# A change to a kernel

A Trainium2 kernel in Tile for eight cores. Each change is traced through the code before it is run; then its result is given, and at the end why.

## The inputs

From the reference program:

~~~python
kernel_name = 'mk_flamingo_gated_d1_seqx_r4_51d8a4'
~~~

The reference program's inputs, by name, type and shape, before any split over the cores:

~~~text
x: bfloat16 [16, 256, 256]
ctx_1024: bfloat16 [16, 256, 256]
g_xattn: bfloat16 [1]
g_ffn: bfloat16 [1]
L0_xattn_Wq: bfloat16 [256, 256]
L0_xattn_bq: bfloat16 [256]
L0_xattn_Wk: bfloat16 [256, 256]
L0_xattn_bk: bfloat16 [256]
L0_xattn_Wv: bfloat16 [256, 256]
L0_xattn_bv: bfloat16 [256]
L0_ffn_router_kernel_DE: bfloat16 [256, 8]
L0_ffn_kernel_gating_EDF: bfloat16 [8, 256, 512]
L0_ffn_kernel_up_EDF: bfloat16 [8, 256, 512]
L0_ffn_kernel_down_EFD: bfloat16 [8, 512, 256]
~~~

## The kernel

This version passes the check below. Lines that stand in the diff are not repeated here, as marked.

~~~python
import concourse.bass as bass
import concourse.tile as tile
from concourse import mybir
F32 = mybir.dt.float32
BF16 = mybir.dt.bfloat16
AF = mybir.ActivationFunctionType
OP = mybir.AluOpType
AX = mybir.AxisListType
PSUM = bass.MemoryType.PSUM
P = 128
D = 256
H = 16
HD = 16
E = 8
F = 512
C = 128
EPS = 1e-5
def input_shard_spec():
    ax = ("core_a", "core_b", "hbm")
    return {"x": (ax, None, None), "ctx_1024": (ax, None, None)}
def kernel(tc, ins, outs):
    nc = tc.nc
    x, ctx = ins["x"], ins["ctx_1024"]
    out = outs[0]
    from contextlib import ExitStack
    I32 = mybir.dt.int32
    U32 = mybir.dt.uint32
    F16 = mybir.dt.float16
    ET = mybir.EngineType
    with ExitStack() as st:
        const = st.enter_context(tc.tile_pool(name="const", bufs=1))
        wpool = st.enter_context(tc.tile_pool(name="wpool", bufs=1))
        act = st.enter_context(tc.tile_pool(name="act", bufs=1))
        work = st.enter_context(tc.tile_pool(name="work", bufs=2))
        ps_s = st.enter_context(tc.tile_pool(name="ps_s", bufs=2, space=PSUM))
        ps_o = st.enter_context(tc.tile_pool(name="ps_o", bufs=1, space=PSUM))
        ps_m = st.enter_context(tc.tile_pool(name="ps_m", bufs=2, space=PSUM))
        def ctile(pool, shape, dt, name):
            return pool.tile(shape, dt, name=name, tag=name)
        def wtile(shape, dt, name, bufs=2):
            return work.tile(shape, dt, name=name, tag=name, bufs=bufs)
        def psum_m(shape, dt):
            return ps_m.tile(shape, dt, name="pm", tag="m")
        def psum_s(shape, dt=F32):
            return ps_s.tile(shape, dt, name="sc", tag="sc")
        def psum_o(shape=(P, 2, 512)):
            return ps_o.tile(list(shape), F32, name="po", tag="po")
        xt = ctile(act, [P, 2, 2, D], BF16, "xt")
        ct = ctile(act, [P, 2, 2, D], BF16, "ct")
        brow = ctile(const, [2, H, 32], BF16, "brow")
        gt = ctile(const, [P, 2], BF16, "gt")
# ... lines 52 to 77 stand in the diff
            u_ = ctile(wpool, [P, 2, F], BF16, f"wu{e}")
            d_ = ctile(wpool, [P, 4, D], BF16, f"wd{e}")
            nc.sync.dma_start(out=g_[:], in_=ins["L0_ffn_kernel_gating_EDF"][e].rearrange("(k p) f -> p k f", p=P))
            nc.sync.dma_start(out=u_[:], in_=ins["L0_ffn_kernel_up_EDF"][e].rearrange("(k p) f -> p k f", p=P))
            nc.sync.dma_start(out=d_[:], in_=ins["L0_ffn_kernel_down_EFD"][e].rearrange("(k p) d -> p k d", p=P))
# ... lines 83 to 128 stand in the diff
                ev(out=dst[:, :, :, 0:HD], in_=pt[:].rearrange("p k (h i) -> p k h i", h=H))
        def xpose(src, b, dst, ev):
# ... lines 131 to 385 stand in the diff
            cc.remote_dma_broadcast_einops(every[:], mine[:].rearrange("p b j d -> p (b j d)"), remote_sem=recv,
                                           repeat="R p f -> S p R f")
            cc.wait_inc(recv, 16, acquire=[every[:]])
        ov = out.rearrange("(r b) (p j) d -> b p r (j d)", b=2, j=2)
        for b in range(2):
            nc.sync.dma_start(out=ov[b], in_=every[:].rearrange("p r (b f) -> b p r f", b=2)[b])
~~~

## The check

Each version is built for the chip and then run in the instruction-level simulator with its race detector on. The run must end, and the outputs must be finite and agree with the reference within bounds. A version can fail by a data race, a semaphore race, a deadlock, NaN or inf, wrong values, a read of memory that it has not written, or a refusal by the build. The simulator fills memory that was never written with NaN and refuses most reads of bytes that still belong to an earlier tile. Tile gives a tile its slot at its first write; tiles of one tag take their slots in the order in which the code first writes them, while other ready work may be reordered; a deadlock over slots is found when the kernel is built.

## Change 1, to the kernel above

~~~diff
--- before.py
+++ after.py
@@ -52,26 +52,64 @@
         bvb = ctile(const, [P, D], BF16, "bvb")
         wr = ctile(const, [P, 2, E], BF16, "wr")
         w_in = {n: ctile(wpool, [P, 2, D], BF16, "raw" + n) for n in ("Wk", "Wq", "Wv")}
-        nc.vector.memset(brow[:], 0.0)
-        def ldw(n):
-            nc.scalar.dma_start(out=w_in[n][:], in_=ins["L0_xattn_" + n].rearrange("(k p) d -> p k d", p=P))
+        wqp = ctile(wpool, [P, 2, H, 32], BF16, "wqp")
+        wkp = ctile(wpool, [P, 2, H, 32], BF16, "wkp")
+        wvT = ctile(wpool, [P, 2, D], BF16, "wvT")
+        ident = ctile(const, [P, P], BF16, "ident")
+        mhalf = ctile(const, [P, 2], F32, "mhalf")
+        va = ctile(act, [P, 2, 2, H, HD + 1], BF16, "va")
+        tg = ctile(const, [P, 2], F32, "tg")
+        dume = ctile(const, [P, 1], F32, "dume")
+        warm = ctile(const, [P, 512], BF16, "warm")
+        bqk = ctile(const, [P, 4, 2], F32, "bqk")
+        cT = ctile(act, [P, 2, 4, P], BF16, "cT")
+        xnT = ctile(act, [P, 2, 4, P], BF16, "xnT")
+        qT = ctile(act, [P, 2, 4, 2 * P], BF16, "qT")
+        kT = ctile(act, [P, 2, 4, 2 * P], BF16, "kT")
+        x1 = ctile(act, [P, 2, 2, D], F32, "x1")
+        mine = ctile(act, [P, 2, 2, D], BF16, "mine")
+        xb = ctile(act, [P, 2, 2, D], F32, "xb")
+        tbv = ctile(const, [P, D], F32, "tbv")
+        identf = ctile(const, [P, P], F32, "identf")
+        onesf = ctile(const, [P, P], F32, "onesf")
+        tri = ctile(const, [P, P], BF16, "tri")
+        ones = ctile(const, [P, P], BF16, "ones")
+        iotac = ctile(const, [P, C], BF16, "iotac")
+        iota8 = ctile(const, [P, E], F32, "iota8")
+        wrc = ctile(const, [P, 2, E], F32, "wrc")
+        wrf = ctile(const, [P, 2, E], F32, "wrf")
+        V, A, T, G = nc.vector, nc.scalar, nc.tensor, nc.gpsimd
+        MS = tc.manual_schedule(engines={ET.PE, ET.Activation, ET.DVE, ET.Pool, ET.SP})
+        MS.__enter__()
+        def ldw(eng, n):
+            eng.dma_start(out=w_in[n][:], in_=ins["L0_xattn_" + n].rearrange("(k p) d -> p k d", p=P))
         def ldx(b):
             nc.sync.dma_start(out=xt[:, b], in_=x[b].rearrange("(p j) d -> p j d", j=2))
         def ldc(b):
             nc.sync.dma_start(out=ct[:, b], in_=ctx[b].rearrange("(p j) d -> p j d", j=2))
+        V.memset(warm[:], 1.0)
+        V.memset(brow[:], 0.0)
+        V.memset(wkp[:], 0.0)
+        V.memset(wqp[:], 0.0)
+        V.memset(dume[:], 0.0)
         ldx(0)
-        ldw("Wk")
+        ldw(A, "Wk")
         ldc(0)
-        ldw("Wq")
+        ldw(A, "Wq")
+        G.memset(ident[:], 0.0)
+        G.affine_select(out=ident[:], in_=ident[:], compare_op=OP.not_equal, fill=1.0, base=0,
+                        pattern=[[-1, P]], channel_multiplier=1)
+        G.memset(mhalf[:], -0.5)
         nc.sync.dma_start(out=brow[0:1, :, 0:HD], in_=ins["L0_xattn_bq"].rearrange("(o h i) -> o h i", o=1, h=H))
         nc.sync.dma_start(out=brow[1:2, :, 0:HD], in_=ins["L0_xattn_bk"].rearrange("(o h i) -> o h i", o=1, h=H))
-        ldw("Wv")
+        A.activation(dume[:], dume[:], AF.Exp)
+        ldw(nc.sync, "Wv")
         nc.sync.dma_start(out=gt[:, 0:1], in_=ins["g_xattn"][:].partition_broadcast(P))
         ldx(1)
         ldc(1)
         nc.sync.dma_start(out=bvb[:], in_=ins["L0_xattn_bv"][:].partition_broadcast(P))
+        nc.sync.dma_start(out=wr[:], in_=ins["L0_ffn_router_kernel_DE"].rearrange("(k p) e -> p k e", p=P))
         nc.sync.dma_start(out=gt[:, 1:2], in_=ins["g_ffn"][:].partition_broadcast(P))
-        nc.sync.dma_start(out=wr[:], in_=ins["L0_ffn_router_kernel_DE"].rearrange("(k p) e -> p k e", p=P))
         wg, wu, wd = [], [], []
         for e in range(E):
             g_ = ctile(wpool, [P, 2, F], BF16, f"wg{e}")
@@ -83,46 +121,33 @@
             wg.append(g_)
             wu.append(u_)
             wd.append(d_)
-        wqp = ctile(wpool, [P, 2, H, 32], BF16, "wqp")
-        wkp = ctile(wpool, [P, 2, H, 32], BF16, "wkp")
-        wvT = ctile(wpool, [P, 2, D], BF16, "wvT")
-        nc.vector.memset(wkp[:], 0.0)
-        nc.vector.memset(wqp[:], 0.0)
-        dume = ctile(const, [P, 1], F32, "dume")
-        nc.vector.memset(dume[:], 0.0)
-        nc.scalar.activation(dume[:], dume[:], AF.Exp)
-        ident = ctile(const, [P, P], BF16, "ident")
-        nc.gpsimd.memset(ident[:], 0.0)
-        nc.gpsimd.affine_select(out=ident[:], in_=ident[:], compare_op=OP.not_equal, fill=1.0, base=0,
-                                pattern=[[-1, P]], channel_multiplier=1)
-        mhalf = ctile(const, [P, 2], F32, "mhalf")
-        nc.gpsimd.memset(mhalf[:], -0.5)
-        va = ctile(act, [P, 2, 2, H, HD + 1], BF16, "va")
-        nc.gpsimd.memset(va[:, :, :, :, HD:HD + 1], 1.0)
-        tg = ctile(const, [P, 2], F32, "tg")
-        def layernorm(srcs, tagp):
+        def vcopy(out, in_):
+            V.tensor_copy(out=out, in_=in_)
+        def acopy(out, in_):
+            A.copy(out=out, in_=in_)
+        def ln_stats(srcs, tagp):
             n = len(srcs)
             mv = wtile([P, n, 2], F32, "mv" + tagp)
             bs = wtile([P, n, 6], F32, "bs" + tagp)
             for i, s in enumerate(srcs):
-                nc.vector.bn_stats(out=bs[:, i], in_=s)
-                nc.vector.bn_aggr(out=mv[:, i, :], in_=bs[:, i])
+                V.bn_stats(out=bs[:, i], in_=s)
+            for i, s in enumerate(srcs):
+                V.bn_aggr(out=mv[:, i, :], in_=bs[:, i])
             ve = wtile([P, n], F32, "ve" + tagp)
-            nc.vector.tensor_scalar(out=ve[:], in0=mv[:, :, 1], scalar1=EPS, scalar2=None, op0=OP.add)
+            V.tensor_scalar(out=ve[:], in0=mv[:, :, 1], scalar1=EPS, scalar2=None, op0=OP.add)
             rs = wtile([P, n], F32, "rs" + tagp)
-            nc.gpsimd.tensor_tensor(out=rs[:], in0=ve[:], in1=mhalf[:, 0:n], op=OP.pow)
+            G.tensor_tensor(out=rs[:], in0=ve[:], in1=mhalf[:, 0:n], op=OP.pow)
             return mv, rs
-        bqk = ctile(const, [P, 4, 2], F32, "bqk")
-        cT = ctile(act, [P, 2, 4, P], BF16, "cT")
-        xnT = ctile(act, [P, 2, 4, P], BF16, "xnT")
-        qT = ctile(act, [P, 2, 4, 2 * P], BF16, "qT")
-        kT = ctile(act, [P, 2, 4, 2 * P], BF16, "kT")
+        def ln_apply(dst, srcs, mv, rs):
+            for j, s in enumerate(srcs):
+                V.tensor_scalar(out=dst[:, j], in0=s, scalar1=mv[:, j, 0:1], scalar2=rs[:, j:j + 1],
+                                op0=OP.subtract, op1=OP.mult)
         def w_transposes(n, dst, ev):
             pt = psum_m([P, 2, D], BF16)
             for dk in range(2):
                 for ek in range(2):
-                    nc.tensor.transpose(out=pt[:, dk, ek * P:(ek + 1) * P],
-                                        in_=w_in[n][:, ek, dk * P:(dk + 1) * P], identity=ident[:])
+                    T.transpose(out=pt[:, dk, ek * P:(ek + 1) * P], in_=w_in[n][:, ek, dk * P:(dk + 1) * P],
+                                identity=ident[:])
             if n == "Wv":
                 ev(out=dst[:], in_=pt[:])
             else:
@@ -131,255 +156,315 @@
             pt = psum_m([P, 2, 2, P], BF16)
             for j in range(2):
                 for dk in range(2):
-                    nc.tensor.transpose(out=pt[:, dk, j], in_=src[:, j, dk * P:(dk + 1) * P], identity=ident[:])
+                    T.transpose(out=pt[:, dk, j], in_=src[:, j, dk * P:(dk + 1) * P], identity=ident[:])
             ev(out=dst[:, :, 2 * b:2 * b + 2], in_=pt[:])
-        def proj(b, dst, wp, src, bi, alloc, ng, engs):
-            for g0 in range(0, 4, ng):
-                pp = alloc([P, ng, 2 * P], F32)
-                for gg in range(ng):
-                    g = g0 + gg
-                    for dk in range(2):
-                        nc.tensor.matmul(pp[:, gg], lhsT=wp[:, dk, 4 * g:4 * g + 4].rearrange("p h i -> p (h i)"),
-                                         rhs=src[:, dk, 2 * b:2 * b + 2].rearrange("p j t -> p (j t)"),
-                                         start=(dk == 0), stop=(dk == 1))
-                for gg in range(ng):
-                    g = g0 + gg
-                    if engs[g] == "v":
-                        nc.vector.tensor_scalar(out=dst[:, b, g], in0=pp[:, gg], scalar1=bqk[:, g, bi:bi + 1],
-                                                scalar2=None, op0=OP.add)
-                    else:
-                        nc.scalar.activation(dst[:, b, g], pp[:, gg], AF.Identity, bias=bqk[:, g, bi:bi + 1])
-        def ln1(b):
-            mv, rs = layernorm([xt[:, b, j] for j in range(2)], "1")
-            xn = wtile([P, 2, D], BF16, "xn")
-            for j in range(2):
-                nc.vector.tensor_scalar(out=xn[:, j], in0=xt[:, b, j], scalar1=mv[:, j, 0:1],
-                                        scalar2=rs[:, j:j + 1], op0=OP.subtract, op1=OP.mult)
-            return xn
+        def proj(b, dst, wp, src, bi, alloc, g0, ng, engs):
+            pp = alloc([P, ng, 2 * P], F32)
+            for gg in range(ng):
+                g = g0 + gg
+                for dk in range(2):
+                    T.matmul(pp[:, gg], lhsT=wp[:, dk, 4 * g:4 * g + 4].rearrange("p h i -> p (h i)"),
+                             rhs=src[:, dk, 2 * b:2 * b + 2].rearrange("p j t -> p (j t)"),
+                             start=(dk == 0), stop=(dk == 1))
+            for gg in range(ng):
+                g = g0 + gg
+                if engs[gg] == "v":
+                    V.tensor_scalar(out=dst[:, b, g], in0=pp[:, gg], scalar1=bqk[:, g, bi:bi + 1],
+                                    scalar2=None, op0=OP.add)
+                else:
+                    A.activation(dst[:, b, g], pp[:, gg], AF.Identity, bias=bqk[:, g, bi:bi + 1])
         def vproj(b):
             pv = psum_m([P, 2, D], F32)
             for j in range(2):
                 for dk in range(2):
-                    nc.tensor.matmul(pv[:, j], lhsT=cT[:, dk, 2 * b + j], rhs=wvT[:, dk],
-                                     start=(dk == 0), stop=(dk == 1))
-            nc.vector.tensor_scalar(out=va[:, b, :, :, 0:HD], in0=pv[:].rearrange("p j (h i) -> p j h i", h=H),
-                                    scalar1=tg[:, 0:1], scalar2=None, op0=OP.mult)
-        vcopy = nc.vector.tensor_copy
-        def acopy(out, in_):
-            nc.scalar.copy(out=out, in_=in_)
-        xn0 = ln1(0)
+                    T.matmul(pv[:, j], lhsT=cT[:, dk, 2 * b + j], rhs=wvT[:, dk], start=(dk == 0), stop=(dk == 1))
+            V.tensor_scalar(out=va[:, b, :, :, 0:HD], in0=pv[:].rearrange("p j (h i) -> p j h i", h=H),
+                            scalar1=tg[:, 0:1], scalar2=None, op0=OP.mult)
+        pwm_ = psum_s([P, 512])
+        for i in range(6):
+            T.matmul(pwm_[:], lhsT=warm[:, 0:P], rhs=warm[:], start=True, stop=True)
+        mv0, rs0 = ln_stats([xt[:, 0, j] for j in range(2)], "1")
         w_transposes("Wk", wkp, acopy)
         xpose(ct[:, 0], 0, cT, acopy)
-        w_transposes("Wq", wqp, vcopy)
+        w_transposes("Wq", wqp, acopy)
         pb = psum_m([P, 4, 2], BF16)
         for g in range(4):
-            nc.tensor.transpose(out=pb[:, g, :], in_=brow[:, 4 * g:4 * g + 4, :].rearrange("o h i -> o (h i)"),
-                                identity=ident[0:2, 0:2])
+            T.transpose(out=pb[:, g, :], in_=brow[:, 4 * g:4 * g + 4, :].rearrange("o h i -> o (h i)"),
+                        identity=ident[0:2, 0:2])
+        xn0 = wtile([P, 2, D], BF16, "xn")
+        ln_apply(xn0, [xt[:, 0, j] for j in range(2)], mv0, rs0)
         vcopy(out=bqk[:], in_=pb[:])
+        proj(0, kT, wkp, cT, 1, psum_s, 0, 4, "aaaa")
         xpose(xn0, 0, xnT, vcopy)
-        proj(0, kT, wkp, cT, 1, psum_s, 4, "svvv")
-        proj(0, qT, wqp, xnT, 0, psum_s, 4, "vsss")
+        proj(0, qT, wqp, xnT, 0, psum_s, 0, 4, "vvvv")
         w_transposes("Wv", wvT, vcopy)
-        nc.scalar.activation(tg[:, 0:1], gt[:, 0:1], AF.Tanh)
-        vproj(0)
-        x1 = ctile(act, [P, 2, 2, D], F32, "x1")
-        mine = ctile(act, [P, 2, 2, D], BF16, "mine")
-        xb = ctile(act, [P, 2, 2, D], F32, "xb")
-        def attention(b):
-            po = psum_o()
-            pov = po[:, :, 0:H * (HD + 1)].rearrange("p j (h i) -> p j h i", h=H)
-            for hp in range(8):
-                g, hh = divmod(hp * 2, 4)
-                sc = psum_s([P, 2, 2, 2 * P])
-                for kt in range(2):
-                    for i in range(2):
-                        r = 32 * (hh + i)
-                        nc.tensor.matmul(sc[:, i, kt], lhsT=kT[r:r + 32, b, g, kt * P:(kt + 1) * P],
-                                         rhs=qT[r:r + 32, b, g, :], start=True, stop=True)
-                pr = wtile([P, 2, 2, 2 * P], BF16, "pr", 3)
-                nc.scalar.activation(pr[:], sc[:], AF.Exp, scale=0.25)
+        G.memset(va[:, :, :, :, HD:HD + 1], 1.0)
+        G.tensor_copy(out=identf[:], in_=ident[:])
+        G.memset(onesf[:], 1.0 / D)
+        G.memset(tri[:], 1.0)
+        G.affine_select(out=tri[:], in_=tri[:], compare_op=OP.is_gt, fill=0.0, base=0,
+                        pattern=[[1, P]], channel_multiplier=-1)
+        G.affine_select(out=tri[:], in_=tri[:], compare_op=OP.not_equal, fill=512.0, base=0,
+                        pattern=[[-1, P]], channel_multiplier=1)
+        G.memset(ones[:], 1.0)
+        G.iota(iotac[:], pattern=[[1, C]], base=0, channel_multiplier=0, allow_small_or_imprecise_dtypes=True)
+        G.iota(iota8[:], pattern=[[1, E]], base=0, channel_multiplier=0, allow_small_or_imprecise_dtypes=True)
+        po = {}
+        def scores(b, hp):
+            g, hh = divmod(hp * 2, 4)
+            sc = psum_s([P, 2, 2, 2 * P])
+            for kt in range(2):
                 for i in range(2):
-                    h = hp * 2 + i
+                    r = 32 * (hh + i)
+                    T.matmul(sc[:, i, kt], lhsT=kT[r:r + 32, b, g, kt * P:(kt + 1) * P],
+                             rhs=qT[r:r + 32, b, g, :], start=True, stop=True)
+            pr = wtile([P, 2, 2, 2 * P], BF16, "pr", 3)
+            A.activation(pr[:], sc[:], AF.Exp, scale=0.25)
+            return pr
+        def av(b, hp, pr):
+            if hp == 0:
+                po[b] = psum_o()
+            pov = po[b][:, :, 0:H * (HD + 1)].rearrange("p j (h i) -> p j h i", h=H)
+            for i in range(2):
+                h = hp * 2 + i
+                for j in range(2):
+                    for kt in range(2):
+                        T.matmul(pov[:, j, h], lhsT=pr[:, i, kt, j * P:(j + 1) * P], rhs=va[:, b, kt, h],
+                                 start=(kt == 0), stop=(kt == 1))
+        def attn_out(b):
+            pov = po[b][:, :, 0:H * (HD + 1)].rearrange("p j (h i) -> p j h i", h=H)
+            rl = wtile([P, 2, H], F32, "rl")
+            V.reciprocal(out=rl[:], in_=pov[:, :, :, HD])
+            at = wtile([P, 2, H, HD], F32, "at")
+            V.tensor_tensor(out=at[:], in0=pov[:, :, :, 0:HD],
+                            in1=rl[:].unsqueeze(3).to_broadcast([P, 2, H, HD]), op=OP.mult)
+            V.tensor_tensor(out=x1[:, b], in0=at[:].rearrange("p j h i -> p j (h i)"), in1=xb[:, b], op=OP.add)
+        def route_steps(b, big):
+            R = {}
+            def s0():
+                ptf = psum_m([P, 2, 2, P], F32)
+                for j in range(2):
+                    for dk in range(2):
+                        T.transpose(out=ptf[:, dk, j], in_=x1[:, b, j, dk * P:(dk + 1) * P], identity=identf[:])
+                x1T = wtile([P, 2, 2, P], F32, "x1T")
+                big(out=x1T[:], in_=ptf[:])
+                R["x1T"] = x1T
+                R["mv"], R["rs"] = ln_stats([x1[:, b, j] for j in range(2)], "2")
+            def s1():
+                pl = psum_m([P, 2, E], F32)
+                for j in range(2):
+                    for dk in range(2):
+                        T.matmul(pl[:, j], lhsT=R["x1T"][:, dk, j], rhs=wrc[:, dk], start=(dk == 0), stop=(dk == 1))
+                lg = wtile([P, 2, E], F32, "lg")
+                vcopy(out=lg[:], in_=pl[:])
+                mx = wtile([P, 2, 8], F32, "mx")
+                ix = wtile([P, 2, 8], U32, "ix")
+                for j in range(2):
+                    V.max(out=mx[:, j], in_=lg[:, j])
+                for j in range(2):
+                    V.max_index(out=ix[:, j], in_max=mx[:, j], in_values=lg[:, j])
+                ixf = wtile([P, 2, 2], F32, "ixf")
+                vcopy(out=ixf[:], in_=ix[:, :, 0:2])
+                E12 = wtile([P, 2, 2, E], F32, "E12")
+                V.tensor_tensor(out=E12[:].rearrange("p j k e -> p (j k) e"),
+                                in0=iota8[:].unsqueeze(1).to_broadcast([P, 4, E]),
+                                in1=ixf[:].rearrange("p j k -> p (j k)").unsqueeze(2).to_broadcast([P, 4, E]),
+                                op=OP.is_equal)
+                m2 = wtile([P, 2, E], BF16, "m2")
+                V.tensor_tensor(out=m2[:], in0=E12[:, :, 0], in1=E12[:, :, 1], op=OP.add)
+                hi = wtile([P, 2, D], BF16, "hi")
+                ln_apply(hi, [x1[:, b, j] for j in range(2)], R["mv"], R["rs"])
+                zz = wtile([P, 2, 8], F32, "zz")
+                G.tensor_tensor(out=zz[:], in0=mx[:], in1=mx[:, :, 0:1].to_broadcast([P, 2, 8]), op=OP.subtract)
+                G.tensor_tensor(out=zz[:], in0=zz[:], in1=R["rs"][:].unsqueeze(2).to_broadcast([P, 2, 8]), op=OP.mult)
+                R.update(m2=m2, E12=E12, hi=hi, zz=zz)
+            def s2():
+                m2 = R["m2"]
+                pp = psum_m([P, 3, E], F32)
+                T.matmul(pp[:, 0], lhsT=tri[:], rhs=m2[:, 0], start=True, stop=True)
+                T.matmul(pp[:, 1], lhsT=ones[:], rhs=m2[:, 0], start=True, stop=False)
+                T.matmul(pp[:, 1], lhsT=tri[:], rhs=m2[:, 1], start=False, stop=True)
+                for j in range(2):
+                    T.matmul(pp[:, 2], lhsT=ones[:], rhs=m2[:, j], start=(j == 0), stop=(j == 1))
+                pos = wtile([P, 3, E], F32, "pos")
+                V.tensor_scalar(out=pos[:], in0=pp[:], scalar1=-512.0, scalar2=None, op0=OP.add)
+                nn = wtile([1, E], I32, "nn")
+                V.tensor_scalar(out=nn[:], in0=pos[0:1, 2], scalar1=512.0, scalar2=None, op0=OP.add)
+                S = wtile([P, 2, E, C], BF16, "S")
+                for e in range(E):
                     for j in range(2):
-                        for kt in range(2):
-                            nc.tensor.matmul(pov[:, j, h], lhsT=pr[:, i, kt, j * P:(j + 1) * P], rhs=va[:, b, kt, h],
-                                             start=(kt == 0), stop=(kt == 1))
-            rl = wtile([P, 2, H], F32, "rl")
-            nc.vector.reciprocal(out=rl[:], in_=pov[:, :, :, HD])
-            at = wtile([P, 2, H, HD], F32, "at")
-            nc.vector.tensor_tensor(out=at[:], in0=pov[:, :, :, 0:HD],
-                                    in1=rl[:].unsqueeze(3).to_broadcast([P, 2, H, HD]), op=OP.mult)
-            nc.vector.tensor_tensor(out=x1[:, b], in0=at[:].rearrange("p j h i -> p j (h i)"), in1=xb[:, b],
-                                    op=OP.add)
-        tbv = ctile(const, [P, D], F32, "tbv")
-        nc.gpsimd.tensor_scalar(out=tbv[:], in0=bvb[:], scalar1=tg[:, 0:1], scalar2=None, op0=OP.mult)
-        for b in range(2):
-            for j in range(2):
-                nc.gpsimd.tensor_tensor(out=xb[:, b, j], in0=xt[:, b, j], in1=tbv[:], op=OP.add)
-        attention(0)
-        xn1 = ln1(1)
-        xpose(ct[:, 1], 1, cT, vcopy)
-        xpose(xn1, 1, xnT, vcopy)
-        proj(1, kT, wkp, cT, 1, psum_m, 2, "vvvv")
-        proj(1, qT, wqp, xnT, 0, psum_m, 2, "vvvv")
-        vproj(1)
-        identf = ctile(const, [P, P], F32, "identf")
-        nc.gpsimd.tensor_copy(out=identf[:], in_=ident[:])
-        onesf = ctile(const, [P, P], F32, "onesf")
-        nc.gpsimd.memset(onesf[:], 1.0 / D)
-        tri = ctile(const, [P, P], BF16, "tri")
-        nc.gpsimd.memset(tri[:], 1.0)
-        nc.gpsimd.affine_select(out=tri[:], in_=tri[:], compare_op=OP.is_gt, fill=0.0, base=0,
-                                pattern=[[1, P]], channel_multiplier=-1)
-        nc.gpsimd.affine_select(out=tri[:], in_=tri[:], compare_op=OP.not_equal, fill=512.0, base=0,
-                                pattern=[[-1, P]], channel_multiplier=1)
-        ones = ctile(const, [P, P], BF16, "ones")
-        nc.gpsimd.memset(ones[:], 1.0)
-        iotac = ctile(const, [P, C], F16, "iotac")
-        nc.gpsimd.iota(iotac[:], pattern=[[1, C]], base=512, channel_multiplier=0,
-                       allow_small_or_imprecise_dtypes=True)
-        iota8 = ctile(const, [P, E], F32, "iota8")
-        nc.gpsimd.iota(iota8[:], pattern=[[1, E]], base=0, channel_multiplier=0,
-                       allow_small_or_imprecise_dtypes=True)
-        wrc = ctile(const, [P, 2, E], F32, "wrc")
-        wrf = ctile(const, [P, 2, E], F32, "wrf")
-        nc.gpsimd.tensor_copy(out=wrf[:], in_=wr[:])
-        pwm = psum_m([P, E], F32)
-        for dk in range(2):
-            nc.tensor.matmul(pwm[:], lhsT=onesf[:], rhs=wrf[:, dk], start=(dk == 0), stop=(dk == 1))
-        nc.vector.tensor_tensor(out=wrc[:], in0=wrf[:], in1=pwm[:].unsqueeze(1).to_broadcast([P, 2, E]),
-                                op=OP.subtract)
-        attention(1)
-        nc.scalar.activation(tg[:, 1:2], gt[:, 1:2], AF.Tanh)
-        def route(b):
-            R = {}
-            ptf = psum_m([P, 2, 2, P], F32)
-            for j in range(2):
-                for dk in range(2):
-                    nc.tensor.transpose(out=ptf[:, dk, j], in_=x1[:, b, j, dk * P:(dk + 1) * P], identity=identf[:])
-            x1T = wtile([P, 2, 2, P], F32, "x1T")
-            vcopy(out=x1T[:], in_=ptf[:])
-            pl = psum_m([P, 2, E], F32)
-            for j in range(2):
-                for dk in range(2):
-                    nc.tensor.matmul(pl[:, j], lhsT=x1T[:, dk, j], rhs=wrc[:, dk], start=(dk == 0), stop=(dk == 1))
-            mv, rs = layernorm([x1[:, b, j] for j in range(2)], "2")
-            lg = wtile([P, 2, E], F32, "lg")
-            vcopy(out=lg[:], in_=pl[:])
-            mx = wtile([P, 2, 8], F32, "mx")
-            ix = wtile([P, 2, 8], U32, "ix")
-            for j in range(2):
-                nc.vector.max(out=mx[:, j], in_=lg[:, j])
-                nc.vector.max_index(out=ix[:, j], in_max=mx[:, j], in_values=lg[:, j])
-            ixf = wtile([P, 2, 2], F32, "ixf")
-            vcopy(out=ixf[:], in_=ix[:, :, 0:2])
-            E12 = wtile([P, 2, 2, E], F32, "E12")
-            nc.vector.tensor_tensor(out=E12[:].rearrange("p j k e -> p (j k) e"),
-                                    in0=iota8[:].unsqueeze(1).to_broadcast([P, 4, E]),
-                                    in1=ixf[:].rearrange("p j k -> p (j k)").unsqueeze(2).to_broadcast([P, 4, E]),
-                                    op=OP.is_equal)
-            m2 = wtile([P, 2, E], BF16, "m2")
-            nc.vector.tensor_tensor(out=m2[:], in0=E12[:, :, 0], in1=E12[:, :, 1], op=OP.add)
-            pp = psum_m([P, 3, E], F32)
-            nc.tensor.matmul(pp[:, 0], lhsT=tri[:], rhs=m2[:, 0], start=True, stop=True)
-            nc.tensor.matmul(pp[:, 1], lhsT=ones[:], rhs=m2[:, 0], start=True, stop=False)
-            nc.tensor.matmul(pp[:, 1], lhsT=tri[:], rhs=m2[:, 1], start=False, stop=True)
-            for j in range(2):
-                nc.tensor.matmul(pp[:, 2], lhsT=ones[:], rhs=m2[:, j], start=(j == 0), stop=(j == 1))
-            pos = wtile([P, 3, E], F32, "pos")
-            vcopy(out=pos[:], in_=pp[:])
-            S = wtile([P, 2, E, C], BF16, "S")
-            for e in range(E):
-                for j in range(2):
-                    nc.vector.tensor_scalar(out=S[:, j, e], in0=iotac[:], scalar1=pos[:, j, e:e + 1], scalar2=None,
-                                            op0=OP.is_equal)
-            hi = wtile([P, 2, D], BF16, "hi")
-            for j in range(2):
-                nc.vector.tensor_scalar(out=hi[:, j], in0=x1[:, b, j], scalar1=mv[:, j, 0:1],
-                                        scalar2=rs[:, j:j + 1], op0=OP.subtract, op1=OP.mult)
-            zz = wtile([P, 2, 8], F32, "zz")
-            nc.gpsimd.tensor_tensor(out=zz[:], in0=mx[:], in1=mx[:, :, 0:1].to_broadcast([P, 2, 8]), op=OP.subtract)
-            nc.gpsimd.tensor_tensor(out=zz[:], in0=zz[:], in1=rs[:].unsqueeze(2).to_broadcast([P, 2, 8]), op=OP.mult)
-            tz = wtile([P, 2, 8], F32, "tz")
-            nc.scalar.activation(tz[:], zz[:], AF.Tanh, scale=0.5)
-            dn = wtile([P, 2, 8], F32, "dn")
-            nc.vector.tensor_scalar(out=dn[:], in0=tz[:], scalar1=-1.0, scalar2=1.0, op0=OP.mult, op1=OP.add)
-            nc.vector.reciprocal(out=dn[:], in_=dn[:])
-            es = wtile([P, 2, 8], F32, "es")
-            nc.vector.scalar_tensor_tensor(out=es[:], in0=tz[:], scalar=1.0, in1=dn[:], op0=OP.add, op1=OP.mult)
-            p1 = wtile([P, 2], F32, "p1")
-            nc.vector.tensor_reduce(out=p1[:], in_=es[:], axis=AX.X, op=OP.add)
-            nc.vector.reciprocal(out=p1[:], in_=p1[:])
-            dd = wtile([P, 2], F32, "dd")
-            nc.vector.scalar_tensor_tensor(out=dd[:], in0=es[:, :, 1], scalar=-1.0, in1=p1[:], op0=OP.add, op1=OP.mult)
-            th = wtile([P, 2], F32, "th")
-            nc.scalar.activation(th[:], dd[:], AF.Tanh, scale=-0.5)
-            w12 = wtile([P, 2, 2], F32, "w12")
-            nc.gpsimd.tensor_scalar(out=w12[:, :, 0], in0=th[:], scalar1=0.5, scalar2=0.5, op0=OP.mult, op1=OP.add)
-            nc.gpsimd.tensor_scalar(out=w12[:, :, 1], in0=th[:], scalar1=-0.5, scalar2=0.5, op0=OP.mult, op1=OP.add)
-            wa = wtile([P, 2, 2, E], F32, "wa")
-            nc.gpsimd.tensor_tensor(out=wa[:].rearrange("p j k e -> p (j k) e"),
-                                    in0=E12[:].rearrange("p j k e -> p (j k) e"),
-                                    in1=w12[:].rearrange("p j k -> p (j k)").unsqueeze(2).to_broadcast([P, 4, E]),
-                                    op=OP.mult)
-            wt = wtile([P, 2, E], BF16, "wt")
-            nc.gpsimd.tensor_tensor(out=wt[:], in0=wa[:, :, 0], in1=wa[:, :, 1], op=OP.add)
-            xg = wtile([P, 2, E, C], BF16, "xg")
-            for eg in range(2):
-                for m in range(2):
-                    pg = psum_m([P, 4, C], F32)
-                    for j in range(2):
-                        nc.tensor.matmul(pg[:].rearrange("p e c -> p (e c)"), lhsT=hi[:, j, m * P:(m + 1) * P],
-                                         rhs=S[:, j, 4 * eg:4 * eg + 4].rearrange("p e c -> p (e c)"),
-                                         start=(j == 0), stop=(j == 1))
-                    (vcopy if m == 0 else acopy)(out=xg[:, m, 4 * eg:4 * eg + 4], in_=pg[:])
+                        V.tensor_scalar(out=S[:, j, e], in0=iotac[:], scalar1=pos[:, j, e:e + 1], scalar2=None,
+                                        op0=OP.is_equal)
+                R.update(pos=pos, nn=nn, S=S)
+            def s3():
+                tz = wtile([P, 2, 8], F32, "tz")
+                A.activation(tz[:], R["zz"][:], AF.Tanh, scale=0.5)
+                dn = wtile([P, 2, 8], F32, "dn")
+                V.tensor_scalar(out=dn[:], in0=tz[:], scalar1=-1.0, scalar2=1.0, op0=OP.mult, op1=OP.add)
+                V.reciprocal(out=dn[:], in_=dn[:])
+                es = wtile([P, 2, 8], F32, "es")
+                V.scalar_tensor_tensor(out=es[:], in0=tz[:], scalar=1.0, in1=dn[:], op0=OP.add, op1=OP.mult)
+                p1 = wtile([P, 2], F32, "p1")
+                V.tensor_reduce(out=p1[:], in_=es[:], axis=AX.X, op=OP.add)
+                V.reciprocal(out=p1[:], in_=p1[:])
+                dd = wtile([P, 2], F32, "dd")
+                V.scalar_tensor_tensor(out=dd[:], in0=es[:, :, 1], scalar=-1.0, in1=p1[:], op0=OP.add, op1=OP.mult)
+                R["dd"] = dd
+            def s4():
+                th = wtile([P, 2], F32, "th")
+                A.activation(th[:], R["dd"][:], AF.Tanh, scale=-0.5)
+                w12 = wtile([P, 2, 2], F32, "w12")
+                G.tensor_scalar(out=w12[:, :, 0], in0=th[:], scalar1=0.5, scalar2=0.5, op0=OP.mult, op1=OP.add)
+                G.tensor_scalar(out=w12[:, :, 1], in0=th[:], scalar1=-0.5, scalar2=0.5, op0=OP.mult, op1=OP.add)
+                wa = wtile([P, 2, 2, E], F32, "wa")
+                G.tensor_tensor(out=wa[:].rearrange("p j k e -> p (j k) e"),
+                                in0=R["E12"][:].rearrange("p j k e -> p (j k) e"),
+                                in1=w12[:].rearrange("p j k -> p (j k)").unsqueeze(2).to_broadcast([P, 4, E]),
+                                op=OP.mult)
+                wt = wtile([P, 2, E], BF16, "wt")
+                G.tensor_tensor(out=wt[:], in0=wa[:, :, 0], in1=wa[:, :, 1], op=OP.add)
+                R["wt"] = wt
+            return R, [s0, s1, s2, s3, s4]
+        def gather(R, eg, evs):
+            if eg == 0:
+                R["xg"] = wtile([P, 2, E, C], BF16, "xg")
+            for m in range(2):
+                pg = psum_m([P, 4, C], F32)
+                for j in range(2):
+                    T.matmul(pg[:].rearrange("p e c -> p (e c)"), lhsT=R["hi"][:, j, m * P:(m + 1) * P],
+                             rhs=R["S"][:, j, 4 * eg:4 * eg + 4].rearrange("p e c -> p (e c)"),
+                             start=(j == 0), stop=(j == 1))
+                evs[m](out=R["xg"][:, m, 4 * eg:4 * eg + 4], in_=pg[:])
+        def slot_weights(R):
             pw = psum_m([P, E], F32)
             for e in range(E):
                 for j in range(2):
-                    nc.tensor.matmul(pw[:, e:e + 1], lhsT=S[:, j, e], rhs=wt[:, j, e:e + 1], start=(j == 0), stop=(j == 1))
-            wsl = wtile([P, E], F32, "wsl")
-            vcopy(out=wsl[:], in_=pw[:])
-            R.update(xg=xg, S=S, wsl=wsl, pos=pos)
-            return R
-        def scat_t(R):
-            ST = wtile([P, E, 2, P], BF16, "ST")
-            for eg in range(2):
-                pt = psum_m([P, 4, 2, P], BF16)
-                for ei in range(4):
-                    for j in range(2):
-                        nc.tensor.transpose(out=pt[:, ei, j], in_=R["S"][:, j, 4 * eg + ei], identity=ident[:])
-                (vcopy if eg else acopy)(out=ST[:, 4 * eg:4 * eg + 4], in_=pt[:])
-            R["ST"] = ST
-        def experts(b, R):
-            xg, wsl = R["xg"], R["wsl"]
-            ys = wtile([P, E, D], BF16, "ys")
-            for e in range(E):
-                pgu = psum_s([P, 2, 4, C])
-                for gu, w in ((0, wg), (1, wu)):
-                    for f in range(4):
-                        for dk in range(2):
-                            nc.tensor.matmul(pgu[:, gu, f], lhsT=w[e][:, dk, f * P:(f + 1) * P], rhs=xg[:, dk, e],
-                                             start=(dk == 0), stop=(dk == 1))
-                sg = wtile([P, 4, C], BF16, "sg", 3)
-                nc.scalar.activation(sg[:], pgu[:, 0], AF.Silu)
-                hT = wtile([P, 4, C], BF16, "hT", 3)
-                nc.vector.tensor_tensor(out=hT[:], in0=pgu[:, 1], in1=sg[:], op=OP.mult)
-                py = psum_m([P, D], F32)
+                    T.matmul(pw[:, e:e + 1], lhsT=R["S"][:, j, e], rhs=R["wt"][:, j, e:e + 1],
+                             start=(j == 0), stop=(j == 1))
+            R["wsl"] = wtile([P, E], F32, "wsl")
+            vcopy(out=R["wsl"][:], in_=pw[:])
+        def scat_t(R, eg, ev):
+            if eg == 0:
+                R["ST"] = wtile([P, E, 2, P], BF16, "ST")
+            pt = psum_m([P, 4, 2, P], BF16)
+            for ei in range(4):
+                for j in range(2):
+                    T.transpose(out=pt[:, ei, j], in_=R["S"][:, j, 4 * eg + ei], identity=ident[:])
+            ev(out=R["ST"][:, 4 * eg:4 * eg + 4], in_=pt[:])
+        def ffn_in(R, e):
+            pgu = psum_s([P, 2, 4, C])
+            for gu, w in ((0, wg), (1, wu)):
                 for f in range(4):
-                    nc.tensor.matmul(py[:], lhsT=hT[:, f], rhs=wd[e][:, f], start=(f == 0), stop=(f == 3))
-                nc.scalar.activation(ys[:, e], py[:], AF.Copy, scale=wsl[:, e:e + 1])
-            pf = psum_o()
+                    for dk in range(2):
+                        T.matmul(pgu[:, gu, f], lhsT=w[e][:, dk, f * P:(f + 1) * P], rhs=R["xg"][:, dk, e],
+                                 start=(dk == 0), stop=(dk == 1))
+            sg = wtile([P, 4, C], BF16, "sg", 3)
+            A.activation(sg[:], pgu[:, 0], AF.Silu)
+            hT = wtile([P, 4, C], BF16, "hT", 3)
+            V.tensor_tensor(out=hT[:], in0=pgu[:, 1], in1=sg[:], op=OP.mult)
+            return hT
+        def ffn_out(R, e, hT):
+            if e == 0:
+                R["ys"] = wtile([P, E, D], BF16, "ys")
+            py = psum_m([P, D], F32)
+            for f in range(4):
+                T.matmul(py[:], lhsT=hT[:, f], rhs=wd[e][:, f], start=(f == 0), stop=(f == 3))
+            A.activation(R["ys"][:, e], py[:], AF.Copy, scale=R["wsl"][:, e:e + 1])
+        def scatter(R, e):
+            if e == 0:
+                R["pf"] = psum_o()
             for j in range(2):
-                for e in range(E):
-                    nc.tensor.matmul(pf[:, j, 0:D], lhsT=R["ST"][:, e, j], rhs=ys[:, e], start=(e == 0), stop=(e == E - 1))
-                nc.vector.scalar_tensor_tensor(out=mine[:, b, j], in0=pf[:, j, 0:D], scalar=tg[:, 1:2], in1=x1[:, b, j],
-                                               op0=OP.mult, op1=OP.add)
-        R0 = route(0)
-        scat_t(R0)
-        R1 = route(1)
-        experts(0, R0)
-        scat_t(R1)
-        experts(1, R1)
+                T.matmul(R["pf"][:, j, 0:D], lhsT=R["ST"][:, e, j], rhs=R["ys"][:, e], start=(e == 0), stop=(e == E - 1))
+        def finish(b, R):
+            for j in range(2):
+                V.scalar_tensor_tensor(out=mine[:, b, j], in0=R["pf"][:, j, 0:D], scalar=tg[:, 1:2], in1=x1[:, b, j],
+                                       op0=OP.mult, op1=OP.add)
+        mv1 = {}
+        def b1_ln():
+            mv1["s"] = ln_stats([xt[:, 1, j] for j in range(2)], "1")
+        def b1_xn():
+            mv1["xn"] = wtile([P, 2, D], BF16, "xn")
+            ln_apply(mv1["xn"], [xt[:, 1, j] for j in range(2)], *mv1["s"])
+        def xb_prep():
+            G.tensor_scalar(out=tbv[:], in0=bvb[:], scalar1=tg[:, 0:1], scalar2=None, op0=OP.mult)
+            for b in range(2):
+                for j in range(2):
+                    G.tensor_tensor(out=xb[:, b, j], in0=xt[:, b, j], in1=tbv[:], op=OP.add)
+            G.tensor_copy(out=wrf[:], in_=wr[:])
+        def router_centre():
+            pwm = psum_m([P, E], F32)
+            for dk in range(2):
+                T.matmul(pwm[:], lhsT=onesf[:], rhs=wrf[:, dk], start=(dk == 0), stop=(dk == 1))
+            V.tensor_tensor(out=wrc[:], in0=wrf[:], in1=pwm[:].unsqueeze(1).to_broadcast([P, 2, E]), op=OP.subtract)
+        R0, r0 = route_steps(0, vcopy)
+        R1, r1 = route_steps(1, acopy)
+        def tanh0():
+            A.activation(tg[:, 0:1], gt[:, 0:1], AF.Tanh)
+        fill = {
+            0: [tanh0, lambda: vproj(0), b1_ln],
+            1: [xb_prep, lambda: xpose(ct[:, 1], 1, cT, vcopy)],
+            2: [b1_xn, lambda: proj(1, kT, wkp, cT, 1, psum_m, 0, 2, "vv")],
+            3: [lambda: xpose(mv1["xn"], 1, xnT, vcopy)],
+            4: [lambda: proj(1, kT, wkp, cT, 1, psum_m, 2, 2, "vv")],
+            5: [lambda: proj(1, qT, wqp, xnT, 0, psum_m, 0, 2, "vv")],
+            6: [lambda: proj(1, qT, wqp, xnT, 0, psum_m, 2, 2, "vv")],
+            7: [lambda: vproj(1)],
+            8: [router_centre],
+            9: [lambda: attn_out(0)],
+            10: [r0[0]],
+            11: [],
+            12: [r0[1]],
+            13: [],
+            14: [r0[2]],
+            15: [r0[3]],
+        }
+        prs = {}
+        N = 16
+        prs[0] = scores(0, 0)
+        for p in range(N):
+            if p + 1 < N:
+                prs[p + 1] = scores((p + 1) // 8, (p + 1) % 8)
+            if p == 0:
+                for f in fill[0]:
+                    f()
+            av(p // 8, p % 8, prs.pop(p))
+            if p > 0:
+                for f in fill[p]:
+                    f()
+        r0[4]()
+        A.activation(tg[:, 1:2], gt[:, 1:2], AF.Tanh)
+        gather(R0, 0, (vcopy, acopy))
+        attn_out(1)
+        gather(R0, 1, (vcopy, acopy))
+        r1[0]()
+        slot_weights(R0)
+        def moe(b, R, fill):
+            hs = {}
+            for s in range(E + 2):
+                if s < E:
+                    hs[s] = ffn_in(R, s)
+                for f in fill.get(s, ()):
+                    f()
+                if 0 <= s - 1 < E:
+                    ffn_out(R, s - 1, hs.pop(s - 1))
+                if 0 <= s - 2 < E:
+                    scatter(R, s - 2)
+            finish(b, R)
+        moe(0, R0, {
+            0: [lambda: scat_t(R0, 0, vcopy)],
+            1: [r1[1], lambda: scat_t(R0, 1, acopy)],
+            2: [],
+            3: [r1[2]],
+            4: [r1[3]],
+            5: [r1[4]],
+            6: [lambda: gather(R1, 0, (vcopy, acopy))],
+            7: [lambda: gather(R1, 1, (vcopy, acopy)), lambda: slot_weights(R1)],
+        })
+        moe(1, R1, {
+            0: [lambda: scat_t(R1, 0, vcopy)],
+            1: [lambda: scat_t(R1, 1, acopy)],
+        })
+        MS.__exit__(None, None, None)
         every = ctile(act, [P, 8, 1024], BF16, "every")
         with tc.collective(replica_groups=[list(range(8))], shared_outs=[every[:]], sems=1) as cc:
             (recv,) = cc.sems
~~~

### Trace

1. The diff in order.
 - Hunk 1: all `const`, `act` and `wpool` tiles are named early. A new `warm` tile ([P, 512] BF16, 1 KiB) appears, and `iotac` becomes BF16. `MS = tc.manual_schedule(engines={PE, Activation, DVE, Pool, SP})` is entered. The load of Wv moves to `nc.sync`, and the load of `wr` moves ahead of `gt[:, 1:2]`.
 - Hunk 2: `layernorm` splits into `ln_stats` (tags mv, bs, ve, rs) and `ln_apply`.
 - Hunk 3: `proj` takes `g0`; six warm-up matmuls use tag `sc`; the constants move; attention splits into `scores` (sc, pr), `av` (po) and `attn_out` (rl, at). The router becomes s0..s4, with `pos` shifted by -512 and a new tile `nn`. The experts become `ffn_in`, `ffn_out`, `scatter` and `finish`. A software pipeline with `fill` and `moe` drives them.
 - Tail: `MS.__exit__` comes before `every` is made.

2. PSUM space. `ps_s` holds two tiles of up to 4 KiB, so 4 banks. `ps_o` holds one [P, 2, 512] F32 tile, 2 banks. `ps_m` holds two tiles of up to 2 KiB, 2 banks. The sum is 8 banks, the whole of PSUM. The new `pwm_` is [P, 512] F32, 2 KiB, within tag `sc`. It fits with nothing to spare, so `po` has exactly one slot.

3. Warm-up. Does `T.matmul(pwm_[:], lhsT=warm[:, 0:P], rhs=warm[:], ...)` read unwritten bytes? `V.memset(warm[:], 1.0)` stands earlier and covers all 512 columns. `pwm_` has no reader and its last access is the sixth matmul, so its slot frees. The next `sc` tiles are the two `proj` tiles, each evacuated at once.

4. Router arithmetic. `tri` has 512 on its diagonal, so a chosen token gets 512 + rank and any other gets a value below 512. With `scalar2=None, op0=OP.add` and -512.0, a chosen token holds its rank and the others are negative. `iotac` now runs 0..127, and every integer there is exact in BF16. The old form compared 512..639 with 512 + rank, so the match set is the same. `nn` adds 512 back to `pos[0:1, 2]` and is read by nothing printed. No wrong value arises here.

5. Names and writers. `tg[:, 0:1]` is written by `tanh0` in `fill[0]`, ahead of `vproj(0)` and `xb_prep`. The ones column of `va` is set by `G.memset` before the pipeline. `xb` is written at p = 1 and read at p = 9. `wrf` is written in `xb_prep` and read by `router_centre` at p = 8; `wrc` is used by `r0[1]` at p = 12. `identf` is written before `r0[0]` at p = 10. Each producer comes first.

6. Engines and operands. The GpSimd operations touch `ve`, `mhalf`, `xb`, `zz`, `th`, `wa`, the constants and other tiles, all in SBUF; none names a PSUM tile. VectorE operations with a PSUM input, such as `in0=pgu[:, 1], in1=sg[:]` for `hT`, have any other tensor input in SBUF. No operand is refused on this ground.

7. Accumulation across the split `scatter`. For e = 0..7 the two groups `R["pf"][:, j, 0:D]`, j = 0 and 1, are open together. Does the start flag of j = 1 clear the bits of j = 0? Each j is 512 F32, that is 2 KiB and one bank. The Trainium skill's PSUM page gives the clear as one bank by the written quadrants, so the two groups do not meet. Closed by the shape `(P, 2, 512)`.

8. Slots of the `work` tags. `pr` has 3 slots; `prs` holds pr(p) and pr(p + 1), two at a time. `hT` and `sg` have 3, with at most two live. The router tags have 2 slots and two batches. `xn` and `mv1` serve two uses. Tag `m` is written and evacuated within each function. None needs a slot whose last reader stands later.

9. Tag `po`, one slot. The first trips: p = 0 issues `scores(0, 1)`, then `fill[0]`, then `av(0, 0, ...)`, which executes `po[0] = psum_o()`. Trips 1..7 are `scores(p + 1)`, `av(p)`, `fill[p]`, all accumulating into po[0]. Its readers are in `attn_out(0)`: the reciprocal of `pov[:, :, :, HD]` and the multiply from `pov[:, :, :, 0:HD]`.

10. Trip p = 8. `scores(1, 1)` comes first, then `av(1, 0, ...)`: `if hp == 0: po[b] = psum_o()`, with b = 1, and at once `T.matmul(pov[:, j, h], ...)` makes its first write. The only slot still belongs to po[0]. Who has read po[0] by then? `attn_out(0)` sits in `fill[9]`, and for p > 0 the fill runs after `av`. So the code order is av(8), fill[8], scores(10), av(9), fill[9] with `attn_out(0)`. The first write of po[1] must wait for reads that the code places later.

11. Can VectorE reach those reads while PE is held? `fill[8]` is `router_centre`: two PE matmuls into `pwm`, then `V.tensor_tensor(out=wrc[:], ..., in1=pwm[:]...)`. On PE, `pwm` stands behind av(8). On VectorE, the `wrc` subtract stands ahead of `attn_out(0)`. The cycle is:
 - av(8) on PE waits for the po slot, released after `attn_out(0)`;
 - `attn_out(0)` on VectorE stands behind the `wrc` subtract;
 - that subtract waits for the `pwm` matmuls;
 - those stand behind av(8) on PE.
 No member can start first.

12. Could the builder reorder out of it? Without the manual region, `attn_out(0)` depends only on po[0], `xb` and its own tiles, and could be moved ahead of the `wrc` subtract; `pwm` could move ahead of av(8). But the region names PE and DVE in `engines`, and the printed name says that their order is the author's. The Trainium skill does not say what this call does, so a small doubt stays. The ring holds whenever both engines keep code order.

13. The other uses of `po` for comparison. `attn_out(1)` precedes `moe(0, ...)`, so pf of batch 0 finds the slot free. `finish(0, R0)` ends that call before `scatter(R1, 0)`. Only the hand-over from batch 0 to batch 1 of attention is reversed.

14. Weighing. The arithmetic, banks, operands and producers of steps 2 to 8 close. Step 11 leaves a cycle over the single slot of `po`, closed by program order on PE and VectorE and independent of timing. A slot cycle is found when the kernel is built, so it is met before any value is computed. The forecast is a deadlock at the build.

Verdict before the run: it deadlocks (chance of passing: 5 in 100).

### Result

The version deadlocked.

~~~text
concourse.bass_interp.DeadlockException: Deadlock detected!
Tile po_524 (needed by I-525, InstMatmult from kernel.py::232) is waiting for a slot of tag 'po' (without tag= or offset=, a tile's tag is its name) of pool 'ps_o' (bufs=1); all of that tag's slots are held by po_348.
If the tiles on a line above must be live at the same time, raise bufs= for their tag or give some of them another tag.
Core 0, ins I-526, InstMatmult from kernel.py::232 deadlocked waiting for instruction I-525, InstMatmult from kernel.py::232 to start in instruction I-526
Core 0, ins I-527, InstMatmult from kernel.py::232 deadlocked waiting for instruction I-526, InstMatmult from kernel.py::232 to start in instruction I-527
Core 0, ins I-531, InstMatmult from kernel.py::232 deadlocked waiting for instruction I-530, InstMatmult from kernels/tile_own_e
~~~

## Trying a fix

Steps 10 and 11 found it: I-525 at line 232 is the first matmul of `av(1, 0, ...)`, and its po_524 waits for po_348, which is `po[0]`. The repair must place `attn_out(0)` between `av(7)` and `av(8)`, since `ps_o` has no bank to spare.

~~~diff
--- before.py
+++ after.py
@@ -409,7 +409,7 @@
             5: [lambda: proj(1, qT, wqp, xnT, 0, psum_m, 0, 2, "vv")],
             6: [lambda: proj(1, qT, wqp, xnT, 0, psum_m, 2, 2, "vv")],
-            7: [lambda: vproj(1)],
+            7: [lambda: vproj(1), lambda: attn_out(0)],
             8: [router_centre],
-            9: [lambda: attn_out(0)],
+            9: [],
             10: [r0[0]],
             11: [],
~~~

`fill[7]` runs after `av(7)`, which completes `po[0]`, and before `av(8)`, so both readers precede the write that needs the slot. `xb` is ready from p = 1, and `x1` is still written before `r0[0]`. No tile or byte is added. In every other tag the slot's previous tile has its last reader earlier in code order. What remains is a value or race fault hidden by the deadlock, such as in the new router arithmetic; that risk looks small. Chance of passing: 88 in 100.

The patched version passed the check.

The run confirms that `attn_out(0)` in `fill[7]` removes the deadlock and that no second fault shows; it was not run on a chip. The patch cures the fault. It gives up leaving batch 0's output work for later than `av(8)`. "The repair must place" is too strong: with `router_centre` moved behind `attn_out(0)`, the ring of step 11 would open too, though no run tested that.

## Why change 1 failed

The rule comes from the stated check and the code order: a slot passes on only after the old tile's last readers, so under a kept order no such reader may stand behind work that waits for the engine the new write holds. Before the change, each `attention(b)` ended with its own reads of `po`, ahead of the next call, and no manual region stood around them.

On a chip. The build stops while the instructions are being ordered, so no program exists and nothing reaches a chip.

The trace in hindsight. The forecast was right, by the right cause. Steps 9 to 11 decided it and hold. The message confirms the slot and its holder; the ring through `pwm` and `wrc` stays likely, since the printed part does not name it. Step 12 left open whether the builder could reorder out of it; the result settles that it did not. One phrase of step 1 is too wide: "all `const`, `act` and `wpool` tiles are named early" leaves out `every`, an `act` tile made after `MS.__exit__`, and the expert weight tiles, which are still named in their load loop; nothing in the forecast rests on it. The patched version passed, which agrees with the finding of steps 2 to 8 that the arithmetic, banks, operands and producers were sound.

To carry over. When a hand-ordered pipeline reuses a tag with one slot, find the trip that first writes the next tile and check that the last reader of the previous tile stands before that write in the code, or else that neither it nor anything ahead of it on its own engine waits, directly or through other work, for that write or for something that stands behind the write on the write's engine.
